# A change to a kernel

A Trainium2 kernel in raw Bass. Each change is traced through the code before it is run; then its result is given, and at the end why.

## The inputs

From the reference program:

~~~python
kernel_name = 'mk_macaron_d2_jaxref_r8_a8c8f8'
~~~

The reference program's inputs, by name, type and shape:

~~~text
L0_attn_x: float32 [1, 2048, 128]
L0_attn_Wq: float32 [128, 128]
L0_attn_Wk: float32 [128, 128]
L0_attn_Wv: float32 [128, 128]
L0_attn_Wo: float32 [128, 128]
L0_ffn_Wr: float32 [8, 128]
L0_ffn_We: float32 [8, 128, 128]
L1_attn_Wq: float32 [128, 128]
L1_attn_bq: float32 [128]
L1_attn_Wk: float32 [128, 128]
L1_attn_bk: float32 [128]
L1_attn_Wv: float32 [128, 128]
L1_attn_bv: float32 [128]
L1_attn_Wo: float32 [128, 128]
L1_attn_bo: float32 [128]
L1_ffn_Wr: float32 [128, 8]
L1_ffn_br: float32 [8]
L1_ffn_W1: float32 [8, 128, 512]
L1_ffn_b1: float32 [8, 512]
L1_ffn_W2: float32 [8, 512, 128]
L1_ffn_b2: float32 [8, 128]
~~~

## The kernel

This version passes the check below. Parts that the changes do not touch are left out, as marked.

~~~python
from contextlib import ExitStack
import concourse.bass as bass
from concourse import mybir
F32 = mybir.dt.float32
BF16 = mybir.dt.bfloat16
I32 = mybir.dt.int32
U32 = mybir.dt.uint32
ALU = mybir.AluOpType
ACT = mybir.ActivationFunctionType
AX = mybir.AxisListType
P = 128
D = 128
N = 2048
T = N // P
BANK = 512
NC = N // BANK
TC = BANK // P
EPS = 1e-5
E = 8
CAP = int(N * 2 / E * 1.5) + 1
BIG = 3.0e38
LA_EPS = 1e-6
H = 16
HD = D // H
HID = 512
HC = HID // P
W1_COLS = HID + HC
NT = N // P + E
SCALE = float(HD) ** -0.5
LAYERS = ["top2", "linear", "top2", "top1", "softmax", "top1"]
GH = 4
UNITS = (H // GH) * NC
TERMS = 9
KROWS = TERMS * HD
KFULL = KROWS + 2
PAD_FROM = KROWS // 32 * 32
KEY_TILES = N // P
STEPS = KEY_TILES * GH
RING = 8
SLOTS = GH * TC * 2
AHEAD = 8
def macaron(nc, x_in, wq0, wk0, wv0, wo0, wr0, we0, wq1, bq1, wk1, bk1, wv1, bv1, wo1, bo1,
            wr1, br1, w11, b11, w21, b21, out):
    with ExitStack() as ctx:
        def sb(name, shape, dt=F32):
            return ctx.enter_context(nc.sbuf_tensor(name, shape, dt))
        def sem(name):
            return ctx.enter_context(nc.semaphore(name))
        X = sb("X", [P, N])
        XN = sb("XN", [P, N])
        XT = sb("XT", [P, N])
# ... lines 52 to 57 left out
        QKV_BIAS = sb("QKV_BIAS", [P, 3])
# ... lines 59 to 63 left out
        ident = sb("ident", [P, P])
# ... lines 65 to 68 left out
        steps128 = sb("steps128", [P, E * T])
        tile_no = sb("tile_no", [P, NT * E])
        ones8 = sb("ones8", [P, E])
        zeros = sb("zeros", [P, D])
        stats = sb("stats", [P, T * 6])
        small = sb("small", [P, 12 * T])
        route = sb("route", [P, 7 * T * E])
        mask = sb("mask", [P, (T + 1) * E], BF16)
        gate = sb("gate", [P, T * E])
        dest = sb("dest", [P, T], U32)
        tile_expert = sb("tile_expert", [P, NT], I32)
        plan = sb("plan", [P, 8 * E])
        plan_big = sb("plan_big", [P, NT * E])
        arena = sb("arena", [P, 16384])
        probs = sb("probs", [P, RING * BANK])
        osb = sb("osb", [P, UNITS * BANK])
        VCUR = sb("VCUR", [P, 2 * KEY_TILES * GH * 32])
        VALL = XN
        psum = ctx.enter_context(nc.psum_tensor("psum", [P, 8 * BANK], F32))
        def bank(b, n=1):
            return psum[:, b * BANK:(b + n) * BANK]
        sorted_in = nc.dram_tensor("sorted_in", [NT * P, D], F32, kind="Internal").ap()
        sorted_out = nc.dram_tensor("sorted_out", [NT * P, D], F32, kind="Internal").ap()
        q_dram = nc.dram_tensor("q_parts", [H, 3, HD, N], BF16, kind="Internal").ap()
        k_dram = nc.dram_tensor("k_parts", [3, D, N], BF16, kind="Internal").ap()
        def col(i, n=T):
            return small[:, i * T:i * T + n]
        def te(i):
            return route[:, i * T * E:(i + 1) * T * E].rearrange("p (t e) -> p t e", e=E)
        def over_experts(ap, m=T):
            return ap.unsqueeze(2).broadcast_to([P, m, E])
        x_loaded = [sem(f"x_loaded{c}") for c in range(NC)]
        consts_done = sem("consts_done")
        w_router = sem("w_router")
        w_top2 = sem("w_top2")
        w_linear = sem("w_linear")
        w_top1 = sem("w_top1")
        w_softmax = sem("w_softmax")
        zero_rows_done = sem("zero_rows_done")
        out_stored = sem("out_stored")
        CONSTS = 23
        stats_done, moments, var_ready, std_ready, normed, turned, xt_ready = (
            sem(n) for n in ("stats_done", "moments", "var_ready", "std_ready", "normed", "turned", "xt_ready"))
        offset_ready, normed_too = sem("offset_ready"), sem("normed_too")
        MOMENTS = 7
        def wait_normed(eng, s, tiles):
            eng.wait_ge(normed, s["k"] * (T // 2) + min(tiles, T // 2))
            if tiles > T // 2:
                eng.wait_ge(normed_too, s["k"] * (T // 2) + tiles - T // 2)
        def layer_sems(k, kind):
# ... lines 119 to 125 left out
                          "v_done", "kv_sum", "kv_blocks", "num_ready", "den_free", "norm_chain",
                          "o_ready", "o_turned", "ot_ready", "out_ready", "added"]
            if kind == "top1":
                names += ["rows_scattered", "bias_in", "t1_done", "xs_ready", "w1_ready", "b2_ready", "h_done",
                          "bias_done", "gelu_done", "y_done", "y_ready", "added"]
                names += [f"rows_gathered{c}" for c in range(NC)]
                names += [f"xs_in{u}" for u in range(4)] + [f"ys_out{u}" for u in range(4)]
            if kind == "softmax":
                names += ["proj_raw", "part1", "rest1", "part2", "part3", "parts_out",
# ... lines 135 to 139 left out
        S = [layer_sems(k, kind) for k, kind in enumerate(LAYERS)]
        def wait_x(eng, k, t):
            if k == 0:
                eng.wait_ge(x_loaded[t // TC], 16)
            elif S[k - 1]["kind"] == "top2":
                eng.wait_ge(S[k - 1]["added_too"], 8 * (t // 4 + 1))
                if t >= 2:
                    eng.wait_ge(S[k - 1]["added"], 16 * ((t + 2) // 4))
            elif S[k - 1]["kind"] == "top1":
                eng.wait_ge(S[k - 1]["added"], t + 1)
            else:
                eng.wait_ge(S[k - 1]["added"], t // TC + 1)
        def norm_vector(vec, s):
            st = stats[:, :].rearrange("p (t s) -> p t s", s=6)
            mean_even, m2_even, mean_odd, m2_odd = st[:, :, 1], st[:, :, 2], st[:, :, 4], st[:, :, 5]
            mean_sum, mean_dif, m2, mean, dif2, dvar, var, std, rstd, offset = (col(i) for i in range(10))
            for t in range(T):
                wait_x(vec, s["k"], t)
                nc.vector.bn_stats(st[:, t, :], X[:, t * P:(t + 1) * P]).then_inc(stats_done, 1)
            vec.wait_ge(stats_done, s["k"] * T + T)
            nc.vector.tensor_tensor(mean_sum, mean_even, mean_odd, ALU.add).then_inc(moments, 1)
            nc.vector.tensor_tensor(mean_dif, mean_even, mean_odd, ALU.subtract).then_inc(moments, 1)
            nc.vector.tensor_tensor(m2, m2_even, m2_odd, ALU.add).then_inc(moments, 1)
            vec.wait_ge(moments, s["k"] * MOMENTS + 2)
            nc.vector.tensor_tensor(dif2, mean_dif, mean_dif, ALU.mult).then_inc(moments, 1)
            nc.vector.tensor_scalar(mean, mean_sum, 0.5, None, ALU.mult).then_inc(moments, 1)
            vec.wait_ge(moments, s["k"] * MOMENTS + 4)
            nc.vector.scalar_tensor_tensor(out=dvar, in0=dif2, scalar=D / 4, in1=m2, op0=ALU.mult,
                                           op1=ALU.add).then_inc(moments, 1)
            vec.wait_ge(moments, s["k"] * MOMENTS + 6)
            nc.vector.tensor_scalar(var, dvar, 1.0 / D, EPS, ALU.mult, ALU.add).then_inc(var_ready, 1)
            vec.wait_ge(std_ready, s["k"] + 1)
            nc.vector.reciprocal(rstd, std).then_inc(moments, 1)
            vec.wait_ge(moments, s["k"] * MOMENTS + 7)
            nc.vector.scalar_tensor_tensor(out=offset, in0=mean, scalar=-1.0, in1=rstd, op0=ALU.mult,
                                           op1=ALU.mult).then_inc(offset_ready, 1)
            for t in range(T // 2):
                nc.vector.tensor_scalar(XN[:, t * P:(t + 1) * P], X[:, t * P:(t + 1) * P], mean[:, t:t + 1],
                                        rstd[:, t:t + 1], ALU.subtract, ALU.mult).then_inc(normed, 1)
        def norm_scalar(act, s):
            act.wait_ge(var_ready, s["k"] + 1)
            nc.scalar.activation(col(7), col(6), ACT.Sqrt).then_inc(std_ready, 1)
            rstd, offset = col(8), col(9)
            act.wait_ge(offset_ready, s["k"] + 1)
            for t in range(T // 2, T):
                nc.scalar.activation(XN[:, t * P:(t + 1) * P], X[:, t * P:(t + 1) * P], ACT.Identity,
                                     bias=offset[:, t:t + 1], scale=rstd[:, t:t + 1]).then_inc(normed_too, 1)
            for c in range(NC):
                act.wait_ge(turned, s["k"] * NC + c + 1)
                nc.scalar.activation(XT[:, c * BANK:(c + 1) * BANK], bank(c), ACT.Copy).then_inc(xt_ready, 1)
        def warm_up(n):
            for _ in range(n):
                nc.tensor.matmul(bank(0), ones[:, :], ones[:, :].unsqueeze(1).broadcast_to([P, BANK // P, P]),
                                 start=True, stop=True)
        def norm_tensor(pe, s):
            pe.wait_ge(consts_done, CONSTS)
            pe.wait_ge(stats_done, s["k"] * T + T - 3)
            warm_up(8)
            for c in range(NC):
                wait_normed(pe, s, TC * (c + 1))
                for i in range(TC):
                    t = c * TC + i
                    mm = nc.tensor.transpose(psum[:, t * P:(t + 1) * P], XN[:, t * P:(t + 1) * P], ident[:, :])
                mm.then_inc(turned, 1)
        LG = bank(6)[:, 0:T * E]
        RANK = bank(7)[:, 0:(T + 1) * E]
# ... lines 206 to 215 left out
        def ranks_tensor(pe, s):
            pe.wait_ge(s["mask_ready"], 1)
            nc.tensor.matmul(RANK, upper[:, :], mask[:, :], start=True, stop=False)
            for d in range(1, T + 1):
                mm = nc.tensor.matmul(RANK[:, d * E:], ones[:, :], mask[:, 0:(T + 1 - d) * E],
                                      start=False, stop=(d == T))
            mm.then_inc(s["ranks_ready"], 1)
# ... lines 223 to 235 left out
        ADD_ORDER = [(e, 2) for e in range(E // 2)]
# ... lines 237 to 305 left out
        def weighted_at(i, u, first_expert, experts):
            return arena[:, bass.ds(i * (2 * E * D) + (u * E * D + first_expert * D), experts * D)]
# ... lines 308 to 338 left out
        QF = arena[:, 0:N]
        KF = arena[:, N:2 * N]
        VF = arena[:, 2 * N:2 * N + T * (D + 1)].rearrange("p (t d) -> p t d", d=D + 1)
        la = 3 * N + 64
        QNEG = arena[:, la:la + 2 * BANK]
        KNEG = arena[:, la + 2 * BANK:la + 4 * BANK]
        KV = arena[:, la + 4 * BANK:la + 4 * BANK + D + H]
        DEN = arena[:, la + 5 * BANK:la + 5 * BANK + 2 * TC * H]
        ON = arena[:, la + 6 * BANK:la + 8 * BANK]
        ONT = arena[:, la + 8 * BANK:la + 10 * BANK]
# ... lines 349 to 384 left out
            def turn(c):
                pe.wait_ge(s["o_ready"], 2 * (c + 1))
                if c >= 1:
                    pe.wait_ge(s["ot_ready"], c)
                for i in range(TC):
                    at = (c % 2) * BANK + i * P
                    mm = nc.tensor.transpose(bank(5)[:, i * P:(i + 1) * P], ON[:, at:at + P], ident[:, :])
                mm.then_inc(s["o_turned"], 1)
# ... lines 393 to 418 left out
                def k_raw(n):
                    return bank(6 + n % 2).rearrange("p (i x) -> p i x", i=2)[:, :, 0:D]
                def k_neg(n):
                    return KNEG[:, (n % 2) * BANK:(n % 2) * BANK + 2 * D].rearrange("p (i x) -> p i x", i=2)
# ... lines 423 to 480 left out
                nc.scalar.activation(ONT[:, (c % 2) * BANK:(c % 2 + 1) * BANK], bank(5), ACT.Copy).then_inc(s["ot_ready"], 1)
        B2 = arena[:, 0:E * D]
        o = E * D
        XS_IN = [arena[:, o + u * P:o + (u + 1) * P] for u in range(4)]
        o += 4 * P
        XS = [arena[:, o + u * P:o + (u + 1) * P] for u in range(2)]
        o += 2 * P
        YS = [arena[:, o + u * D:o + (u + 1) * D] for u in range(4)]
        HB = [probs[:, u * HID:(u + 1) * HID] for u in range(2)]
        HG = [probs[:, (2 + u) * HID:(3 + u) * HID] for u in range(2)]
# ... lines 491 to 494 left out
        YG = XT
        def sorted_steps(eng, step):
            for j in range(6):
                step(j, j % 4, True, j)
            with eng.Fori(0, (NT - 8) // 4) as i:
                for j in range(6, 10):
                    step(i * 4 + j, j % 4, False, None)
            for j in range(NT - 2, NT + 1):
                step(j, j % 4, True, j)
        def expert_of(eng, j):
            where = tile_expert[0:1, j:j + 1] if isinstance(j, int) else tile_expert[0:1, bass.ds(j, 1)]
            return eng.value_load(where, min_val=0, max_val=E - 1)
        def top1_tensor(pe, s):
# ... lines 508 to 512 left out
            def step(j, u, static, at):
                def exists(lag):
                    return not static or 0 <= at - lag < NT
                def back(lag):
                    return not static or at - lag >= 0
                if exists(-1):
                    v = (u + 1) % 4
                    xs_in = (s["xs_in0"], s["xs_in1"], s["xs_in2"], s["xs_in3"])[v]
                    pe.wait_ge(xs_in, 4 * (j + 1 - v) + 16)
                    if back(1):
                        pe.wait_ge(s["xs_ready"], j)
                    nc.tensor.transpose(bank(v % 2)[:, 0:P], XS_IN[v], ident[:, :]).then_inc(s["t1_done"], 1)
                if exists(0):
                    pe.wait_ge(s["xs_ready"], j + 1)
                    pe.wait_ge(s["w1_ready"], j + 1)
                    if back(2):
                        pe.wait_ge(s["bias_done"], j - 1)
                    for c in range(HC):
                        mm = nc.tensor.matmul(bank(2 + u % 2)[:, c * P:(c + 1) * P], W1S[u % 2][:, c * P:(c + 1) * P],
                                              XS[u % 2], start=True, stop=True)
                    mm.then_inc(s["h_done"], 1)
                if exists(1):
                    v = (u + 3) % 4
                    e = expert_of(pe, j - 1)
                    pe.wait_ge(s["gelu_done"], j)
                    if back(3):
                        pe.wait_ge(s["y_ready"], j - 2)
                    for c in range(HC):
                        mm = nc.tensor.matmul(bank(6 + v % 2)[:, 0:D], HG[v % 2][:, c * P:(c + 1) * P],
                                              W2[:, bass.ds(e * HID + c * D, D)], start=(c == 0),
                                              stop=(c == HC - 1))
                    mm.then_inc(s["y_done"], 1)
            pe.wait_ge(s["rows_scattered"], 16 * T)
            warm_up(8)
            pe.wait_ge(s["xs_in0"], 16)
            nc.tensor.transpose(bank(0)[:, 0:P], XS_IN[0], ident[:, :]).then_inc(s["t1_done"], 1)
            sorted_steps(pe, step)
        def top1_vector(vec, s):
            norm_vector(vec, s)
            L, first, work, ranked = te(0), te(2), te(4), te(5)
            top, work_max, slot = col(0), col(2), col(3)
            vec.wait_ge(s["logits_ready"], 1)
            vec.wait_ge(w_top1, 16 * 5)
            nc.vector.tensor_tensor(L, LG.rearrange("p (t e) -> p t e", e=E),
                                    BR1[:, :].unsqueeze(1).broadcast_to([P, T, E]), ALU.add).then_inc(s["routing"], 1)
            vec.wait_ge(s["routing"], 1)
            n = pick(vec, s, 1, L, top, first, work, work_max)
# ... lines 560 to 587 left out
            ended = small[:, 4 * T:4 * T + NT]
            nc.vector.tensor_reduce(ended, before, AX.X, ALU.add).then_inc(s["routing"], 1)
            vec.wait_ge(s["routing"], n + 10)
            nc.vector.tensor_scalar(tile_expert[:, :], ended, float(E - 1), None, ALU.min).then_inc(s["gate_ready"], 1)
            vec.wait_ge(s["gate_ready"], 2)
            def rows_out(j, v):
                nc.vector.tensor_copy(XS[v % 2], bank(v % 2)[:, 0:P]).then_inc(s["xs_ready"], 1)
            def step(j, u, static, at):
                def exists(lag):
                    return not static or 0 <= at - lag < NT
                def back(lag):
                    return not static or at - lag >= 0
                if exists(-1):
                    v = (u + 1) % 4
                    vec.wait_ge(s["t1_done"], j + 2)
                    if back(1):
                        vec.wait_ge(s["h_done"], j)
                    rows_out(j + 1, v)
                if exists(0):
                    vec.wait_ge(s["h_done"], j + 1)
                    vec.wait_ge(s["w1_ready"], j + 1)
                    if back(2):
                        vec.wait_ge(s["gelu_done"], j - 1)
                    hidden = bank(2 + u % 2).rearrange("p (c n) -> p c n", c=HC)
                    bias = W1S[u % 2][:, HID:].unsqueeze(2).broadcast_to([P, HC, P])
                    nc.vector.tensor_tensor(HB[u % 2].rearrange("p (c n) -> p c n", c=HC), hidden, bias,
                                            ALU.add).then_inc(s["bias_done"], 1)
                if exists(1):
                    v = (u + 3) % 4
                    vec.wait_ge(s["y_done"], j)
                    vec.wait_ge(s["b2_ready"], j)
                    if back(5):
                        ys_out = (s["ys_out0"], s["ys_out1"], s["ys_out2"], s["ys_out3"])[v]
                        vec.wait_ge(ys_out, 4 * (j - 1 - v))
                    nc.vector.tensor_tensor(YS[v], bank(6 + v % 2)[:, 0:D], B2S[v],
                                            ALU.add).then_inc(s["y_ready"], 1)
            vec.wait_ge(s["t1_done"], 1)
            rows_out(0, 0)
            sorted_steps(vec, step)
            for t in range(T):
                if t % TC == 0:
                    vec.wait_ge(s[f"rows_gathered{t // TC}"], 16 * TC)
                x_tile = X[:, t * P:(t + 1) * P]
                nc.vector.scalar_tensor_tensor(out=x_tile, in0=YG[:, t * P:(t + 1) * P], scalar=0.5, in1=x_tile,
                                               op0=ALU.mult, op1=ALU.add).then_inc(s["added"], 1)
        def top1_scalar(act, s):
            norm_scalar(act, s)
            def weights_out(j, v):
                e = expert_of(act, j)
                nc.scalar.activation(W1S[v % 2], W1[:, bass.ds(e * W1_COLS, W1_COLS)], ACT.Copy).then_inc(s["w1_ready"], 1)
                nc.scalar.activation(B2S[v % 4], B2[:, bass.ds(e * D, D)], ACT.Copy).then_inc(s["b2_ready"], 1)
            def step(j, u, static, at):
                def exists(lag):
                    return not static or 0 <= at - lag < NT
                def back(lag):
                    return not static or at - lag >= 0
                if exists(-1):
                    if back(1):
                        act.wait_ge(s["h_done"], j)
                        act.wait_ge(s["bias_done"], j)
                    if back(3):
                        act.wait_ge(s["y_ready"], j - 2)
                    weights_out(j + 1, u + 1)
                if exists(0):
                    act.wait_ge(s["bias_done"], j + 1)
                    if back(2):
                        act.wait_ge(s["y_done"], j - 1)
                    nc.scalar.activation(HG[u % 2], HB[u % 2], ACT.Gelu).then_inc(s["gelu_done"], 1)
            act.wait_ge(s["gate_ready"], 2)
            act.wait_ge(w_top1, 16 * 5)
            act.wait_ge(s["bias_in"], 16)
            weights_out(0, 0)
            sorted_steps(act, step)
        def top1_gpsimd(pool, s):
            pool.wait_ge(s["gate_ready"], 1)
            wait_normed(pool, s, T)
            pool.wait_ge(zero_rows_done, 16 * NT)
            for before in S[:s["k"]]:
                if before["kind"] == "top1":
                    pool.wait_ge(before["t1_done"], NT)
            for t in range(T):
                nc.gpsimd.indirect_dma_start(sorted_in[:, :], bass.IndirectOffsetOnAxis(dest[:, t:t + 1], 0),
                                             XN[:, t * P:(t + 1) * P], None
                                             ).then_inc(s["rows_scattered"], 16)
            for u in range(4):
                pool.wait_ge(s[f"ys_out{u}"], 16 * (NT // 4))
            pool.wait_ge(s["logits_ready"], 1)
            for t in range(T):
                nc.gpsimd.indirect_dma_start(YG[:, t * P:(t + 1) * P], None, sorted_out[:, :],
                                             bass.IndirectOffsetOnAxis(dest[:, t:t + 1], 0)
                                             ).then_inc(s[f"rows_gathered{t // TC}"], 16)
        def top1_sync(sp, s):
            wait_x(sp, s["k"], T - 1)
            sp.dma_start(B2, b21.partition_broadcast(P)).then_inc(s["bias_in"], 16)
            sp.wait_ge(s["rows_scattered"], 16 * T)
            xs_in = (s["xs_in0"], s["xs_in1"], s["xs_in2"], s["xs_in3"])
            for u in range(4):
                sp.dma_start(XS_IN[u], sorted_in[u * P:(u + 1) * P, :]).then_inc(xs_in[u], 16)
            ys_out = (s["ys_out0"], s["ys_out1"], s["ys_out2"], s["ys_out3"])
            with sp.Fori(1, NT // 4) as i:
                for u in range(4):
                    sp.wait_ge(s["t1_done"], i * 4 + (u - 3))
                    sp.dma_start(XS_IN[u], sorted_in[bass.ds(i * (4 * P) + u * P, P), :]).then_inc(xs_in[u], 16)
                    sp.wait_ge(s["y_ready"], i * 4 + (u - 3))
                    sp.dma_start(sorted_out[bass.ds(i * (4 * P) + (u - 4) * P, P), :], YS[u]).then_inc(ys_out[u], 16)
            for u in range(4):
                sp.wait_ge(s["y_ready"], NT - 3 + u)
                sp.dma_start(sorted_out[(NT - 4 + u) * P:(NT - 3 + u) * P, :], YS[u]).then_inc(ys_out[u], 16)
        GCOLS = GH * 2 * N
        QS = arena[:, 0:GCOLS // 2].bitcast(BF16)
        KS = arena[:, GCOLS // 2:GCOLS].bitcast(BF16)
        PARTS = [osb[:, i * 3 * N // 2:(i + 1) * 3 * N // 2].bitcast(BF16) for i in range(2)]
        REST = probs
        vcur = VCUR[:, :].rearrange("p (b t h c) -> p b t h c", b=2, t=KEY_TILES, h=GH)
        VHALF = KEY_TILES * GH * 32
# ... lines 703 to 706 left out
        AO = XN
        AOT = XT
        recips = sb("recips", [P, 2 * GH * TC])
        def side_of(n):
            return 1 - n // NC
        def parts_of(n):
            c = n % NC
            return PARTS[side_of(n)].rearrange("p (a n) -> p a n", a=3)[:, :, c * BANK:(c + 1) * BANK]
        def rest_of(n):
            return REST[:, (n % 2) * BANK:(n % 2 + 1) * BANK]
        def bias_of(n):
            return QKV_BIAS[:, side_of(n):side_of(n) + 1]
        def q_at(u):
            return (u & 7) * (GH * BANK)
        def k_at(u):
            return ((u >> 2) & 1) * N
        def cols(buf, rows, base, at, n):
            if isinstance(at, int):
                return buf[0:rows, base + at:base + at + n]
            return buf[0:rows, bass.ds(at + base, n)]
        def cols_from(rows, at, n):
            return rows[:, at:at + n] if isinstance(at, int) else rows[:, bass.ds(at, n)]
        def turn_on_tensor(pe, s, u, more):
            pe.wait_ge(s["max_ready"], u + 1)
            if more:
                pe.wait_ge(s["max_read"], (u + 1) * SLOTS + 1)
            nc.tensor.transpose(bank(3)[0:GH * TC, 0:P], minus_max[:, :], ident[:, :]).then_inc(s["max_turned"], 1)
        HEAD_IN = 16 * (3 + 1)
        REST_IN = 16 * (NC - 1) * GH
        GROUP_IN = 16 * (3 + NC) * GH
        def group_in(u):
            return (u >> 2) * GROUP_IN + REST_IN
# ... lines 739 to 759 left out
        OUT_STEPS = GH + 1
        def turn_outputs(pe, s, c, g):
            n = c * GH + g
            pe.wait_ge(s["o_bank_free"], g * NC + c + 2)
            if n >= 2:
                pe.wait_ge(s["o_scaled"], n - 1)
            for i in range(TC):
                at = (g * NC + c) * BANK + i * P
                mm = nc.tensor.transpose(bank(3 + n % 2)[:, i * P:(i + 1) * P], osb[:, at:at + P], ident[:, :])
            mm.then_inc(s["o_turned"], 1)
        def turn_heads(pe, s, c):
            pe.wait_ge(s["o_scaled"], (c + 1) * GH)
            if c >= 1:
                pe.wait_ge(s["a_ready"], c)
            for i in range(TC):
                t = c * TC + i
                mm = nc.tensor.transpose(bank(5)[:, i * P:(i + 1) * P], AO[:, t * P:(t + 1) * P], ident[:, :])
            mm.then_inc(s["a_turned"], 1)
# ... lines 778 to 786 left out
        def output_step(pe, s, at):
            c, g = at // OUT_STEPS, at % OUT_STEPS
            if g == 1 and c >= 1:
                project_chunk(pe, s, c - 1)
            if g == 0 and c >= 1:
                turn_heads(pe, s, c - 1)
            if g < GH and c < NC:
                turn_outputs(pe, s, c, g)
# ... lines 795 to 826 left out
            def values(n, kt, parity):
                pe.wait_ge(s["exp_done"], n * STEPS + GH * (kt + 1))
                if kt == 0:
                    pe.wait_ge(s["v_cur"], n + 1)
                    pe.wait_ge(s["o_bank_free"], n + 1)
                for j in range(GH):
                    slot = (kt * GH + j) % RING
                    mm = nc.tensor.matmul(bank(7)[32 * j:32 * j + 32, :], vcur[:, parity, kt, j, :],
                                          probs[:, slot * BANK:(slot + 1) * BANK], start=(kt == 0),
                                          stop=(kt == KEY_TILES - 1))
                mm.then_inc(s["pv_done"], 1)
# ... lines 838 to 884 left out
        def softmax_vector(vec, s):
# ... lines 886 to 898 left out
            def read_max(u, slot):
                if slot == 0 and not (isinstance(u, int) and u == 0):
                    vec.wait_ge(s["max_ready"], u)
                vec.wait_ge(s["max_raw"], u * SLOTS + (slot + 1))
                nc.vector.tensor_reduce(halves[:, slot:slot + 1], bank(3 + 2 * (slot % 2), 2), AX.X,
                                        ALU.max).then_inc(s["max_read"], 1)
            def join_halves(u):
                vec.wait_ge(s["max_read"], (u + 1) * SLOTS)
                nc.vector.tensor_reduce(minus_max[:, :], halves[:, :].rearrange("p (m h) -> p m h", h=2), AX.X,
                                        ALU.max, negate=True).then_inc(s["max_ready"], 1)
            def split_shift(u):
                vec.wait_ge(s["max_turned"], u + 1)
                if not (isinstance(u, int) and u == 0):
                    vec.wait_ge(s["shift_in"], u * 32)
                nc.vector.tensor_copy(shift_parts[:, 0:P], bank(3)[0:GH * TC, 0:P]).then_inc(s["rest1"], 1)
                vec.wait_ge(s["rest1"], 2 * NC + u + 1)
                nc.vector.tensor_tensor(shift_parts[:, P:2 * P], bank(3)[0:GH * TC, 0:P], shift_parts[:, 0:P],
                                        ALU.subtract).then_inc(s["shift_split"], 1)
# ... lines 917 to 936 left out
            for c in range(NC):
                if c == 1:
                    vec.wait_ge(s["bo_added"], T)
                for g in range(H // GH):
# ... lines 941 to 949 left out
                    nc.vector.tensor_tensor(ao[:, :, g, :, :], turned[:, :, :, 0:HD],
                                            r.unsqueeze(3).broadcast_to([P, TC, GH, HD]), ALU.mult).then_inc(s["o_scaled"], 1)
            add_chunk(vec, s, NC - 1)
        def add_chunk(vec, s, c):
            vec.wait_ge(s["out_ready"], c + 1)
            x_chunk = X[:, c * BANK:(c + 1) * BANK]
            nc.vector.tensor_tensor(x_chunk, bank(6), x_chunk, ALU.add).then_inc(s["added"], 1)
        def softmax_scalar(act, s):
            norm_scalar(act, s)
            for n in range(2 * NC + 1):
                if n < 2 * NC:
                    act.wait_ge(s["proj_raw"], n + 1)
                    nc.scalar.activation(parts_of(n)[:, 0, :], bank(4 + n % 2), ACT.Identity,
                                         bias=bias_of(n)).then_inc(s["part1"], 1)
                if n >= 1:
                    act.wait_ge(s["rest1"], n)
                    nc.scalar.activation(parts_of(n - 1)[:, 1, :], rest_of(n - 1), ACT.Copy).then_inc(s["part2"], 1)
            for c in range(NC):
                act.wait_ge(s["v_raw"], c + 1)
                nc.scalar.activation(VALL[:, c * BANK:(c + 1) * BANK], bank(6 + c % 2),
                                     ACT.Copy).then_inc(s["v_all"] if c < NC - 1 else s["o_bank_free"], 1)
            def keep_outputs(n):
                act.wait_ge(s["pv_done"], (n + 1) * KEY_TILES)
                to = osb[:, n * BANK:(n + 1) * BANK] if isinstance(n, int) else osb[:, bass.ds(n * BANK, BANK)]
                nc.scalar.activation(to, bank(7), ACT.Copy).then_inc(s["o_bank_free"], 1)
            def unit(n, last):
                first = isinstance(n, int) and n == 0
                for i in range(STEPS):
                    kt = i // GH
                    act.wait_ge(s["score_ready"], n * STEPS + (i + 1))
                    if i % GH == 0 and not (first and kt < RING // GH):
                        act.wait_ge(s["pv_done"], n * KEY_TILES + (kt - RING // GH + 1))
                    slot = i % RING
                    nc.scalar.activation(probs[:, slot * BANK:(slot + 1) * BANK], bank(i % 3), ACT.Exp,
                                         scale=SCALE).then_inc(s["exp_done"], 1)
                    if i == GH - 1 and not first:
                        keep_outputs(n - 1)
                    if last and i % GH == GH - 1 and kt % OUT_STEPS == 0 and kt > 0:
                        heads_out(kt // OUT_STEPS - 1)
            def heads_out(c):
                act.wait_ge(s["a_turned"], c + 1)
                nc.scalar.activation(AOT[:, c * BANK:(c + 1) * BANK], bank(5), ACT.Identity,
                                     bias=QKV_BIAS[:, 2:3]).then_inc(s["a_ready"], 1)
            nc.scalar.activation(warm_exp[:, :], ones8[:, :], ACT.Exp).then_inc(s["exp_loaded"], 1)
            act.wait_ge(s["part3"], 2 * NC)
            unit(0, False)
            with act.Fori(1, UNITS - 1) as n:
                unit(n, False)
            unit(UNITS - 1, True)
            keep_outputs(UNITS - 1)
            heads_out(NC - 1)
# ... lines 1001 to 1039 left out
            def load_k(g, j, done):
                for i in range(3):
                    rows = slice(i * 3 * HD, (i + 1) * 3 * HD)
                    part = bass.AP(k_dram.tensor, (i * D + (g * GH + j) * HD) * N, [[0, 3], [N, HD], [1, N]])
                    at = j * 2 * N + (g % 2) * N
                    sp.dma_start(KS[rows, at:at + N], part).then_inc(done, 16)
            def load_q(g, j, c, done):
                at = (((g % 2) * NC + c) * GH + j) * BANK
                head = bass.AP(q_dram.tensor, (g * GH + j) * 3 * HD * N + c * BANK, [[0, 3], [N, 3 * HD], [1, BANK]])
                sp.dma_start(QS[0:KROWS, at:at + BANK], head).then_inc(done, 16)
            def load_heads(g, heads):
                for j in heads:
                    load_k(g, j, s["group_in"])
                    for c in range(NC):
                        load_q(g, j, c, s["group_in"])
            def put_shift(u, place):
                sp.wait_ge(s["shift_split"], u + 1)
                for part in range(2):
                    row = KROWS + part
                    sp.dma_start(cols_from(QS[row:row + 1, :], place * (GH * BANK), GH * BANK),
                                 shift_parts[:, part * P:(part + 1) * P]).then_inc(s["shift_in"], 16)
# ... lines 1061 to 1095 left out
        def _(sp):
# ... lines 1097 to 1114 left out
            for i, b in enumerate((bq1, bk1, bv1)):
                sp.dma_start(QKV_BIAS[:, i:i + 1], b).then_inc(w_softmax, 16)
            sp.dma_start(BO1[:, :], bo1.partition_broadcast(P)).then_inc(w_softmax, 16)
            sp.wait_ge(consts_done, CONSTS)
            for j in range(NT):
                sp.dma_start(sorted_in[j * P:(j + 1) * P, :], zeros[:, :]).then_inc(zero_rows_done, 16)
            for s in S:
                if s["kind"] == "top1":
                    top1_sync(sp, s)
# ... lines 1124 to 1126 left out
            for c in range(NC):
                wait_x(sp, len(LAYERS), (c + 1) * TC - 1)
                sp.dma_start(out_rows[:, c * TC:(c + 1) * TC, :], X3[:, c * TC:(c + 1) * TC, :]).then_inc(out_stored, 16)
            sp.wait_ge(out_stored, 16 * NC)
        @block.gpsimd
        def _(pool):
            nc.gpsimd.memset(ident[:, :], 0.0).then_inc(consts_done, 1)
            nc.gpsimd.memset(upper[:, :], 1.0).then_inc(consts_done, 1)
            nc.gpsimd.memset(ones[:, :], 1.0).then_inc(consts_done, 1)
            nc.gpsimd.memset(block_diag[:, :], 1.0).then_inc(consts_done, 1)
            nc.gpsimd.memset(ones8[:, :], 1.0).then_inc(consts_done, 1)
            nc.gpsimd.memset(zeros[:, :], 0.0).then_inc(consts_done, 1)
            nc.gpsimd.memset(mask[:, T * E:], 0.0).then_inc(consts_done, 1)
            for e in range(E):
                nc.gpsimd.memset(desc[:, :].rearrange("p (t e) -> p t e", e=E)[:, :, e:e + 1],
                                 float(E - e)).then_inc(consts_done, 1)
            pool.wait_ge(consts_done, 15)
            nc.gpsimd.affine_select(out=ident[:, :], in_=ident[:, :], compare_op=ALU.not_equal, fill=1.0, base=0,
                                    pattern=[[-1, P]], channel_multiplier=1).then_inc(consts_done, 1)
            nc.gpsimd.affine_select(out=upper[:, :], in_=upper[:, :], compare_op=ALU.is_gt, fill=0.0, base=0,
                                    pattern=[[1, P]], channel_multiplier=-1).then_inc(consts_done, 1)
            blocks = block_diag[:, :].rearrange("p (h d) -> p h d", d=HD)
            nc.gpsimd.affine_select(out=blocks, in_=blocks, compare_op=ALU.is_ge, fill=0.0, base=0,
                                    pattern=[[-HD, H], [0, HD]], channel_multiplier=1).then_inc(consts_done, 1)
            pool.wait_ge(consts_done, 18)
            nc.gpsimd.affine_select(out=blocks, in_=blocks, compare_op=ALU.is_ge, fill=0.0, base=HD - 1,
                                    pattern=[[HD, H], [0, HD]], channel_multiplier=-1).then_inc(consts_done, 1)
            iota_a = route[:, 0:E * T].bitcast(I32)
            iota_b = plan_big[:, :].bitcast(I32)
            nc.gpsimd.iota(iota_a.rearrange("p (e j) -> p e j", e=E), [[0, E], [P, T]], base=0,
                           channel_multiplier=0).then_inc(consts_done, 1)
            nc.gpsimd.iota(iota_b.rearrange("p (j e) -> p j e", e=E), [[1, NT], [0, E]], base=0,
                           channel_multiplier=0).then_inc(consts_done, 1)
            pool.wait_ge(consts_done, 21)
            nc.gpsimd.tensor_copy(steps128[:, :], iota_a).then_inc(consts_done, 1)
            nc.gpsimd.tensor_copy(tile_no[:, :], iota_b).then_inc(consts_done, 1)
            for s in S:
                for later in S[s["k"]:]:
                    linears = [b["k"] for b in S[:later["k"]] if b["kind"] == "linear"]
                    if later["kind"] == "softmax" and s["k"] == max(linears, default=-1) + 1:
# ... lines 1167 to 1174 left out
        def _(pe):
            for s in S:
                tensor_of[s["kind"]](pe, s)
        @block.vector
        def _(vec):
            vec.wait_ge(consts_done, CONSTS)
            for s in S:
                vector_of[s["kind"]](vec, s)
        @block.scalar
        def _(act):
            for s in S:
                scalar_of[s["kind"]](act, s)
def kernel(L0_attn_x, L0_attn_Wq, L0_attn_Wk, L0_attn_Wv, L0_attn_Wo, L0_ffn_Wr, L0_ffn_We, L1_attn_Wq,
# ... lines 1188 to 1192 left out
    def a(x):
        return np.ascontiguousarray(x)
    def turned(x):
        return np.ascontiguousarray(np.asarray(x).T)
    def row(x):
        return np.ascontiguousarray(x).reshape(-1)
    def column(x):
        return np.ascontiguousarray(x).reshape(-1, 1)
# ... lines 1201 to 1210 left out
    args = [nc.dram_tensor(name, v.shape, mybir.dt.from_np(v.dtype), kind="ExternalInput").ap()
            for name, v in arrays.items()]
    out = nc.dram_tensor("out", (1, N, D), F32, kind="ExternalOutput").ap()
# ... lines 1214 to 1217 left out
~~~

## The check

Each version is built for the chip and then run in the instruction-level simulator with its race detector on. The run must end, and the outputs must be finite and agree with the reference within bounds. A version can fail by a data race, a semaphore race, a deadlock, NaN or inf, wrong values, a read of memory that it has not written, or a refusal by the build. The simulator fills memory that was never written with NaN and refuses most reads of bytes that still belong to an earlier tile.

## Change 1, to the kernel above

~~~diff
--- before.py
+++ after.py
@@ -24,6 +24,8 @@
 HD = D // H
 HID = 512
 HC = HID // P
+ROW = D + 1
+TOKENS_KEPT = 8
 W1_COLS = HID + HC
 NT = N // P + E
 SCALE = float(HD) ** -0.5
@@ -69,13 +71,15 @@
         steps128 = sb("steps128", [P, E * T])
         tile_no = sb("tile_no", [P, NT * E])
         ones8 = sb("ones8", [P, E])
-        zeros = sb("zeros", [P, D])
+        token_no = sb("token_no", [P, T + 1])
+        blank_row = sb("blank_row", [P, ROW])
         stats = sb("stats", [P, T * 6])
         small = sb("small", [P, 12 * T])
         route = sb("route", [P, 7 * T * E])
         mask = sb("mask", [P, (T + 1) * E], BF16)
         gate = sb("gate", [P, T * E])
         dest = sb("dest", [P, T], U32)
+        slot_token = sb("slot_token", [P, TOKENS_KEPT], U32)
         tile_expert = sb("tile_expert", [P, NT], I32)
         plan = sb("plan", [P, 8 * E])
         plan_big = sb("plan_big", [P, NT * E])
@@ -87,8 +91,9 @@
         psum = ctx.enter_context(nc.psum_tensor("psum", [P, 8 * BANK], F32))
         def bank(b, n=1):
             return psum[:, b * BANK:(b + n) * BANK]
-        sorted_in = nc.dram_tensor("sorted_in", [NT * P, D], F32, kind="Internal").ap()
-        sorted_out = nc.dram_tensor("sorted_out", [NT * P, D], F32, kind="Internal").ap()
+        sorted_in = {k: nc.dram_tensor(f"sorted_in{k}", [NT * P, ROW], F32, kind="Internal").ap()
+                     for k, kind in enumerate(LAYERS) if kind == "top1"}
+        y_dram = nc.dram_tensor("y_rows", [N + P, D], F32, kind="Internal").ap()
         q_dram = nc.dram_tensor("q_parts", [H, 3, HD, N], BF16, kind="Internal").ap()
         k_dram = nc.dram_tensor("k_parts", [3, D, N], BF16, kind="Internal").ap()
         def col(i, n=T):
@@ -106,7 +111,8 @@
         w_softmax = sem("w_softmax")
         zero_rows_done = sem("zero_rows_done")
         out_stored = sem("out_stored")
-        CONSTS = 23
+        y_in = [sem(f"y_in{c}") for c in range(NC)]
+        CONSTS = 26
         stats_done, moments, var_ready, std_ready, normed, turned, xt_ready = (
             sem(n) for n in ("stats_done", "moments", "var_ready", "std_ready", "normed", "turned", "xt_ready"))
         offset_ready, normed_too = sem("offset_ready"), sem("normed_too")
@@ -126,9 +132,8 @@
                           "v_done", "kv_sum", "kv_blocks", "num_ready", "den_free", "norm_chain",
                           "o_ready", "o_turned", "ot_ready", "out_ready", "added"]
             if kind == "top1":
-                names += ["rows_scattered", "bias_in", "t1_done", "xs_ready", "w1_ready", "b2_ready", "h_done",
+                names += ["rows_scattered", "bias_in", "t1_done", "xs_ready", "tokens_ready", "numbers_in", "w1_ready", "b2_ready", "h_done",
                           "bias_done", "gelu_done", "y_done", "y_ready", "added"]
-                names += [f"rows_gathered{c}" for c in range(NC)]
                 names += [f"xs_in{u}" for u in range(4)] + [f"ys_out{u}" for u in range(4)]
             if kind == "softmax":
                 names += ["proj_raw", "part1", "rest1", "part2", "part3", "parts_out",
@@ -149,6 +154,11 @@
                 eng.wait_ge(S[k - 1]["added"], t + 1)
             else:
                 eng.wait_ge(S[k - 1]["added"], t // TC + 1)
+        ROWS_AT = 2 * N
+        def xn_tile(s, t):
+            if s["kind"] == "top1":
+                return arena[:, ROWS_AT + t * ROW:ROWS_AT + t * ROW + D]
+            return XN[:, t * D:(t + 1) * D]
         def norm_vector(vec, s):
             st = stats[:, :].rearrange("p (t s) -> p t s", s=6)
             mean_even, m2_even, mean_odd, m2_odd = st[:, :, 1], st[:, :, 2], st[:, :, 4], st[:, :, 5]
@@ -174,7 +184,7 @@
             nc.vector.scalar_tensor_tensor(out=offset, in0=mean, scalar=-1.0, in1=rstd, op0=ALU.mult,
                                            op1=ALU.mult).then_inc(offset_ready, 1)
             for t in range(T // 2):
-                nc.vector.tensor_scalar(XN[:, t * P:(t + 1) * P], X[:, t * P:(t + 1) * P], mean[:, t:t + 1],
+                nc.vector.tensor_scalar(xn_tile(s, t), X[:, t * P:(t + 1) * P], mean[:, t:t + 1],
                                         rstd[:, t:t + 1], ALU.subtract, ALU.mult).then_inc(normed, 1)
         def norm_scalar(act, s):
             act.wait_ge(var_ready, s["k"] + 1)
@@ -182,7 +192,7 @@
             rstd, offset = col(8), col(9)
             act.wait_ge(offset_ready, s["k"] + 1)
             for t in range(T // 2, T):
-                nc.scalar.activation(XN[:, t * P:(t + 1) * P], X[:, t * P:(t + 1) * P], ACT.Identity,
+                nc.scalar.activation(xn_tile(s, t), X[:, t * P:(t + 1) * P], ACT.Identity,
                                      bias=offset[:, t:t + 1], scale=rstd[:, t:t + 1]).then_inc(normed_too, 1)
             for c in range(NC):
                 act.wait_ge(turned, s["k"] * NC + c + 1)
@@ -199,7 +209,7 @@
                 wait_normed(pe, s, TC * (c + 1))
                 for i in range(TC):
                     t = c * TC + i
-                    mm = nc.tensor.transpose(psum[:, t * P:(t + 1) * P], XN[:, t * P:(t + 1) * P], ident[:, :])
+                    mm = nc.tensor.transpose(psum[:, t * P:(t + 1) * P], xn_tile(s, t), ident[:, :])
                 mm.then_inc(turned, 1)
         LG = bank(6)[:, 0:T * E]
         RANK = bank(7)[:, 0:(T + 1) * E]
@@ -481,8 +491,8 @@
                 nc.scalar.activation(ONT[:, (c % 2) * BANK:(c % 2 + 1) * BANK], bank(5), ACT.Copy).then_inc(s["ot_ready"], 1)
         B2 = arena[:, 0:E * D]
         o = E * D
-        XS_IN = [arena[:, o + u * P:o + (u + 1) * P] for u in range(4)]
-        o += 4 * P
+        XS_IN = [arena[:, o + u * ROW:o + (u + 1) * ROW] for u in range(4)]
+        o += 4 * ROW
         XS = [arena[:, o + u * P:o + (u + 1) * P] for u in range(2)]
         o += 2 * P
         YS = [arena[:, o + u * D:o + (u + 1) * D] for u in range(4)]
@@ -501,6 +511,8 @@
                     step(i * 4 + j, j % 4, False, None)
             for j in range(NT - 2, NT + 1):
                 step(j, j % 4, True, j)
+        def nth_top1(s):
+            return LAYERS[:s["k"] + 1].count("top1")
         def expert_of(eng, j):
             where = tile_expert[0:1, j:j + 1] if isinstance(j, int) else tile_expert[0:1, bass.ds(j, 1)]
             return eng.value_load(where, min_val=0, max_val=E - 1)
@@ -521,7 +533,7 @@
                     pe.wait_ge(xs_in, 4 * (j + 1 - v) + 16)
                     if back(1):
                         pe.wait_ge(s["xs_ready"], j)
-                    nc.tensor.transpose(bank(v % 2)[:, 0:P], XS_IN[v], ident[:, :]).then_inc(s["t1_done"], 1)
+                    nc.tensor.transpose(bank(v % 2)[:, 0:P], XS_IN[v][:, 0:D], ident[:, :]).then_inc(s["t1_done"], 1)
                 if exists(0):
                     pe.wait_ge(s["xs_ready"], j + 1)
                     pe.wait_ge(s["w1_ready"], j + 1)
@@ -545,7 +557,7 @@
             pe.wait_ge(s["rows_scattered"], 16 * T)
             warm_up(8)
             pe.wait_ge(s["xs_in0"], 16)
-            nc.tensor.transpose(bank(0)[:, 0:P], XS_IN[0], ident[:, :]).then_inc(s["t1_done"], 1)
+            nc.tensor.transpose(bank(0)[:, 0:P], XS_IN[0][:, 0:D], ident[:, :]).then_inc(s["t1_done"], 1)
             sorted_steps(pe, step)
         def top1_vector(vec, s):
             norm_vector(vec, s)
@@ -592,6 +604,8 @@
             vec.wait_ge(s["gate_ready"], 2)
             def rows_out(j, v):
                 nc.vector.tensor_copy(XS[v % 2], bank(v % 2)[:, 0:P]).then_inc(s["xs_ready"], 1)
+                at = slice(j % TOKENS_KEPT, j % TOKENS_KEPT + 1) if isinstance(j, int) else bass.ds(j & (TOKENS_KEPT - 1), 1)
+                nc.vector.tensor_copy(slot_token[:, at], XS_IN[v][:, D:]).then_inc(s["tokens_ready"], 1)
             def step(j, u, static, at):
                 def exists(lag):
                     return not static or 0 <= at - lag < NT
@@ -626,7 +640,7 @@
             sorted_steps(vec, step)
             for t in range(T):
                 if t % TC == 0:
-                    vec.wait_ge(s[f"rows_gathered{t // TC}"], 16 * TC)
+                    vec.wait_ge(y_in[t // TC], 16 * nth_top1(s))
                 x_tile = X[:, t * P:(t + 1) * P]
                 nc.vector.scalar_tensor_tensor(out=x_tile, in0=YG[:, t * P:(t + 1) * P], scalar=0.5, in1=x_tile,
                                                op0=ALU.mult, op1=ALU.add).then_inc(s["added"], 1)
@@ -659,40 +673,42 @@
             weights_out(0, 0)
             sorted_steps(act, step)
         def top1_gpsimd(pool, s):
+            pool.wait_ge(stats_done, (s["k"] + 1) * T)
+            rows = arena[:, ROWS_AT:ROWS_AT + T * ROW].rearrange("p (t r) -> p t r", r=ROW)
+            nc.gpsimd.tensor_copy(rows[:, :, D:], token_no[:, 0:T].unsqueeze(2)).then_inc(s["numbers_in"], 1)
             pool.wait_ge(s["gate_ready"], 1)
+            pool.wait_ge(s["numbers_in"], 1)
             wait_normed(pool, s, T)
-            pool.wait_ge(zero_rows_done, 16 * NT)
-            for before in S[:s["k"]]:
-                if before["kind"] == "top1":
-                    pool.wait_ge(before["t1_done"], NT)
+            pool.wait_ge(zero_rows_done, 16 * len(sorted_in))
             for t in range(T):
-                nc.gpsimd.indirect_dma_start(sorted_in[:, :], bass.IndirectOffsetOnAxis(dest[:, t:t + 1], 0),
-                                             XN[:, t * P:(t + 1) * P], None
-                                             ).then_inc(s["rows_scattered"], 16)
-            for u in range(4):
-                pool.wait_ge(s[f"ys_out{u}"], 16 * (NT // 4))
-            pool.wait_ge(s["logits_ready"], 1)
-            for t in range(T):
-                nc.gpsimd.indirect_dma_start(YG[:, t * P:(t + 1) * P], None, sorted_out[:, :],
-                                             bass.IndirectOffsetOnAxis(dest[:, t:t + 1], 0)
-                                             ).then_inc(s[f"rows_gathered{t // TC}"], 16)
+                nc.gpsimd.indirect_dma_start(sorted_in[s["k"]], bass.IndirectOffsetOnAxis(dest[:, t:t + 1], 0),
+                                             rows[:, t, :], None).then_inc(s["rows_scattered"], 16)
+            ys_out = (s["ys_out0"], s["ys_out1"], s["ys_out2"], s["ys_out3"])
+            with pool.Fori(0, NT // TOKENS_KEPT) as i:
+                for u in range(TOKENS_KEPT):
+                    pool.wait_ge(s["tokens_ready"], i * TOKENS_KEPT + (u + 1))
+                    pool.wait_ge(s["y_ready"], i * TOKENS_KEPT + (u + 1))
+                    nc.gpsimd.indirect_dma_start(y_dram, bass.IndirectOffsetOnAxis(slot_token[:, u:u + 1], 0),
+                                                 YS[u % 4], None).then_inc(ys_out[u % 4], 16)
         def top1_sync(sp, s):
             wait_x(sp, s["k"], T - 1)
             sp.dma_start(B2, b21.partition_broadcast(P)).then_inc(s["bias_in"], 16)
             sp.wait_ge(s["rows_scattered"], 16 * T)
             xs_in = (s["xs_in0"], s["xs_in1"], s["xs_in2"], s["xs_in3"])
+            rows = sorted_in[s["k"]]
             for u in range(4):
-                sp.dma_start(XS_IN[u], sorted_in[u * P:(u + 1) * P, :]).then_inc(xs_in[u], 16)
-            ys_out = (s["ys_out0"], s["ys_out1"], s["ys_out2"], s["ys_out3"])
+                sp.dma_start(XS_IN[u], rows[u * P:(u + 1) * P, :]).then_inc(xs_in[u], 16)
             with sp.Fori(1, NT // 4) as i:
                 for u in range(4):
                     sp.wait_ge(s["t1_done"], i * 4 + (u - 3))
-                    sp.dma_start(XS_IN[u], sorted_in[bass.ds(i * (4 * P) + u * P, P), :]).then_inc(xs_in[u], 16)
-                    sp.wait_ge(s["y_ready"], i * 4 + (u - 3))
-                    sp.dma_start(sorted_out[bass.ds(i * (4 * P) + (u - 4) * P, P), :], YS[u]).then_inc(ys_out[u], 16)
+                    sp.wait_ge(s["tokens_ready"], i * 4 + (u - 3))
+                    sp.dma_start(XS_IN[u], rows[bass.ds(i * (4 * P) + u * P, P), :]).then_inc(xs_in[u], 16)
             for u in range(4):
-                sp.wait_ge(s["y_ready"], NT - 3 + u)
-                sp.dma_start(sorted_out[(NT - 4 + u) * P:(NT - 3 + u) * P, :], YS[u]).then_inc(ys_out[u], 16)
+                sp.wait_ge(s[f"ys_out{u}"], 16 * (NT // 4))
+            sp.wait_ge(s["logits_ready"], 1)
+            for c in range(NC):
+                sp.dma_start(YG[:, c * BANK:(c + 1) * BANK].rearrange("p (t d) -> p t d", d=D),
+                             y_dram[c * BANK:(c + 1) * BANK, :].rearrange("(t p) d -> p t d", p=P)).then_inc(y_in[c], 16)
         GCOLS = GH * 2 * N
         QS = arena[:, 0:GCOLS // 2].bitcast(BF16)
         KS = arena[:, GCOLS // 2:GCOLS].bitcast(BF16)
@@ -1116,8 +1132,9 @@
                 sp.dma_start(QKV_BIAS[:, i:i + 1], b).then_inc(w_softmax, 16)
             sp.dma_start(BO1[:, :], bo1.partition_broadcast(P)).then_inc(w_softmax, 16)
             sp.wait_ge(consts_done, CONSTS)
-            for j in range(NT):
-                sp.dma_start(sorted_in[j * P:(j + 1) * P, :], zeros[:, :]).then_inc(zero_rows_done, 16)
+            for rows in sorted_in.values():
+                sp.dma_start(rows.rearrange("(j p) c -> p j c", p=P),
+                             blank_row[:, :].unsqueeze(1).broadcast_to([P, NT, ROW])).then_inc(zero_rows_done, 16)
             for s in S:
                 if s["kind"] == "top1":
                     top1_sync(sp, s)
@@ -1135,7 +1152,7 @@
             nc.gpsimd.memset(ones[:, :], 1.0).then_inc(consts_done, 1)
             nc.gpsimd.memset(block_diag[:, :], 1.0).then_inc(consts_done, 1)
             nc.gpsimd.memset(ones8[:, :], 1.0).then_inc(consts_done, 1)
-            nc.gpsimd.memset(zeros[:, :], 0.0).then_inc(consts_done, 1)
+            nc.gpsimd.memset(blank_row[:, :], 0.0).then_inc(consts_done, 1)
             nc.gpsimd.memset(mask[:, T * E:], 0.0).then_inc(consts_done, 1)
             for e in range(E):
                 nc.gpsimd.memset(desc[:, :].rearrange("p (t e) -> p t e", e=E)[:, :, e:e + 1],
@@ -1157,9 +1174,13 @@
                            channel_multiplier=0).then_inc(consts_done, 1)
             nc.gpsimd.iota(iota_b.rearrange("p (j e) -> p j e", e=E), [[1, NT], [0, E]], base=0,
                            channel_multiplier=0).then_inc(consts_done, 1)
-            pool.wait_ge(consts_done, 21)
+            iota_c = route[:, E * T:E * T + T + 1].bitcast(I32)
+            nc.gpsimd.iota(iota_c, [[P, T + 1]], base=0, channel_multiplier=1).then_inc(consts_done, 1)
+            pool.wait_ge(consts_done, 22)
             nc.gpsimd.tensor_copy(steps128[:, :], iota_a).then_inc(consts_done, 1)
             nc.gpsimd.tensor_copy(tile_no[:, :], iota_b).then_inc(consts_done, 1)
+            nc.gpsimd.tensor_copy(token_no[:, :], iota_c).then_inc(consts_done, 1)
+            nc.gpsimd.tensor_copy(blank_row[:, D:], iota_c[:, T:]).then_inc(consts_done, 1)
             for s in S:
                 for later in S[s["k"]:]:
                     linears = [b["k"] for b in S[:later["k"]] if b["kind"] == "linear"]
~~~

### Trace

1. The hunks in order.
- Constants: ROW = 129, TOKENS_KEPT = 8.
- Buffers: `zeros` goes; `token_no` [128,17], `blank_row` [128,129] and `slot_token` [128,8] U32 come.
- DRAM: one `sorted_in` [3072,129] per top1 layer (k = 3, 5); one shared `y_dram` [2176,128]; `sorted_out` goes.
- Semaphores: `y_in` (4), `tokens_ready`, `numbers_in`; `rows_gathered*` goes; CONSTS 23 to 26.
- `xn_tile`: top1 normalised rows move from XN to arena columns 4096 to 6159, stride 129.
- `XS_IN` widens to 129 columns; the PE transposes read `[:, 0:D]`.
- `rows_out` also writes `slot_token[:, j%8]`.
- Pool: writes token numbers, scatters 129-wide rows, then scatters each YS tile to `y_dram` by token.
- SP: waits for tokens before refilling XS_IN, drops its YS stores, and loads YG from `y_dram` in four DMAs.
- Setup: one blank fill per `sorted_in`; a third iota and two copies.

2. Constant counts. Memsets 7 + 8 = 15, three selects make 18, the fourth 19, three iotas 22, four copies 26. This equals `CONSTS = 26`. `pool.wait_ge(consts_done, 22)` needs all earlier increments. `iota_c` is route columns 128 to 144, clear of `iota_a` at 0 to 127. The memset of `blank_row` is ordered before its column-D copy by the waits for 15 and 22. Column D of the blank row is 128*16 + p = 2048 + p, inside 2176 rows.

3. Semaphore total. Two layers lose 4 names each and gain 2 each, and 4 global ones are added: -8 + 4 + 4 = 0. The hardware count does not grow.

4. Arena extents. B2 ends at 1024, XS_IN at 1540, XS at 1796, YS at 2308. W1S and B2S are left out; two W1S of 516 and four B2S of 128 would end at 3852. That is under 4096, though their exact placement is unseen. The rows end at 4096 + 2064 = 6160 of 16384.

5. Is the arena free when rows are written? Vector normalises only after `wait_x` for all sixteen tiles; ScalarE waits `offset_ready`; Pool waits `stats_done` at (k+1)*16. After softmax, `added` reaches 4 only after `out_ready`, behind PE's last score matmuls. After top2, `wait_x` for t = 15 needs `added_too` 32 and `added` 64; the top2 arena readers are left out. `softmax_pads` is left out as well, so which arena rows it fills cannot be settled. The rows lie in QS, whose rows 0 to 71 are reloaded by `load_q` and 72 to 73 by `put_shift`, so lost padding in QS is harmless on the printed loads.

6. Are the scattered rows complete? Pool writes `rows[:, :, D:]` and increments `numbers_in`; before the DMA it waits `numbers_in` 1 and `wait_normed(pool, s, T)`. `zero_rows_done` reaches 32 for two fills, matching `16 * len(sorted_in)`. Each layer has its own `sorted_in`, so the removed wait on the earlier layer's `t1_done` protected a reuse that no longer exists.

7. XS_IN reuse. SP, i = 1, u = 0, waits `t1_done` 1 and `tokens_ready` 1: tile 0 transposed and its token column copied. Middle i = 3, u = 2: both at 11, tile 10. Last i = 5, u = 3: both at 20, tile 19. Vector reads column D after `t1_done`, which PE increments behind its `xs_in` wait, so the load is ordered before the copy.

8. Can `slot_token` be overwritten too early? Tile 8 writes column 0 in step 7. Step 5 waited `ys_out0 >= 4*(5-1-0) = 16`, meaning tile 0's scatter landed. In general `rows_out(j+1)` reuses tile j-7's column, and step j-2 waited on that tile. The last, tile 23 in step 22, reuses tile 15, waited in step 20. Closed by `vec.wait_ge(ys_out, 4 * (j - 1 - v))`. The same wait leaves only one scatter in flight per `ys_out` semaphore, so no counts mix.

9. Pool loop values. `Fori(0, 3)` by eight: i = 0, u = 0 waits 1 and 1; i = 1, u = 3 waits 12; i = 2, u = 7 waits 24 and 24. Each `ys_out` gains 6 * 16 = 96, equal to `16 * (NT // 4)`. No cycle appears: y_ready for tile j+5 needs only tile j's scatter, which Pool issues on y_ready j+1. The operands are legal: U32 offsets in SBUF, data in SBUF, destination DRAM.

10. YG load. SP waits all four `ys_out` at 96 and `logits_ready`, then reads rows c*512 to c*512+511, with token t*128+p going to partition p, tile t. That matches `token_no`. The y_in targets are 16 for k = 3 and 32 for k = 5. The shared `y_dram` is rewritten at k = 5 only after k = 3's `y_in` passed through `added` and the softmax layer. Every real token occupies one slot, so rows 0 to 2047 are written.

11. Do the scatters of different tiles touch the same bytes? Real tokens are unique. Padding is not: every unfilled slot at partition p of any tile keeps token number 2048 + p. One DMA names each such row once, but tiles j and j+1 can name the same one. With 2048 tokens in 3072 slots there are 1024 padding slots over 128 padding rows, so rows must repeat across tiles. The tiles after the last used one are entirely padding and each writes all of rows 2048 to 2175.

12. Is there an order between two such writes? Pool issues tile 22 after `y_ready` 23 and tile 23 after `y_ready` 24, with no wait on `ys_out` between. Vector's y_ready for tile 23 waits only for tile 19's scatter. Thus up to four tiles' scatters may be open. Under the Trainium skill's DMA page, two DMAs on the same engine or queue are not ordered in their writes; only the completion semaphore orders them. At least one tile is always entirely padding: eight experts need at most 16 + 7 = 23 tiles. So tile 23 writes all padding rows, and tiles 20 to 22 are unordered with it; any padding in them collides. With a typical split several tail tiles are blank, and the overlap is then certain.

13. Does this alter values? Padding rows are never read: SP reads rows below 2048 only. The data written is finite, the expert output of a zero row. The overlap is a write against a write in DRAM, harmless to the result but unordered. The earlier scatters into `sorted_in` had many DMAs open too, but on distinct rows, so they do not answer this case. Whether the detector resolves indirect rows by address is not shown.

14. Weighing. Ring depth, counts, arena extents and the YG load close on printed lines. The open place is the repeated padding row of `y_dram`, written by neighbouring scatters with only a wait five tiles back. It meets the definition of a data race, and nothing earlier fails. The forecast is a data race in the Pool scatter loop of layer 3, with real doubt because the bytes are never consumed and the detector may not resolve them.

Verdict before the run: it fails with a data race (chance of passing: 43 in 100).

### Result

The version failed with a data race.

~~~text
RaceCondition: Single-core race (core 0)
WRITE(y_rows) without proper synchronization with prior op WRITE(y_rows) that updates L3_ys_out1 to 16, but this WRITE only waited on L3_ys_out1 >= 0. Both are SDMA packets (numbered per (queue, engine) ring, over the whole run, in the order their producers registered them): prior is packet #17 on SWDGE queue 0 (qPoolDynamic) engine 9; current is packet #19 on SWDGE queue 0 (qPoolDynamic) engine 9: same ring (engine 9), but no packet from #17 up to (not including) #19 carries DMB or WB, and a bit on the later packet itself orders nothing before it. Remedy: DMB or WB on the earlier packet (or o [cut]
Prior Instruction I-760 :  PL DMACopy out=[dt.float32@y_rows_set:[[128, 2176], [1, 128]]] in=[dt.float32@arena_set+1924:[[16384, 128], [1, 128]], dt.uint32@slot_token_set+1:[[8, 128], [1, 1]], R[Pool_last_index_758]] queue=qPoolDynamic mode=Copy oob_is_err=True cce_op=AluOpType.bypass single_packet=False ant_dge_precooked=False  update:S[L3_ys_out1]+=16
Current Instruction I-774 :  PL DMACopy out=[dt.float32@y_rows_set:[[128, 2176], [1, 128]]] in=[dt.float32@arena_set+2180:[[16384, 128], [1, 128]], dt.uint32@slot_token_set+3:[[8, 128], [1, 1]], R[Pool_last_index_772]] queue=qPoolDynamic mode=Copy oob_is_err=True cce_op=AluOpType.bypass single_packet=False ant_dge_precooked=False  update:S[L3_ys_out3]+=16
~~~

## Trying a fix

Steps 11 and 12 found this: I-760 scatters tile 1 (`YS[1]`, `slot_token` column 1, `L3_ys_out1` to 16), I-774 tile 3. Both write `y_rows` on engine 9, waiting for `L3_ys_out1 >= 0` only. The remedy text is cut. Each scatter needs its predecessor's completion.

~~~diff
--- before.py
+++ after.py
@@ -689,4 +689,5 @@
                     pool.wait_ge(s["tokens_ready"], i * TOKENS_KEPT + (u + 1))
                     pool.wait_ge(s["y_ready"], i * TOKENS_KEPT + (u + 1))
+                    pool.wait_ge(ys_out[(u + 3) % 4], i * 32 + 16 * ((u + 3) // 4))
                     nc.gpsimd.indirect_dma_start(y_dram, bass.IndirectOffsetOnAxis(slot_token[:, u:u + 1], 0),
                                                  YS[u % 4], None).then_inc(ys_out[u % 4], 16)
~~~

Each scatter now follows the full completion of the one before, so repeated padding rows are written in order. The targets are 32i for u = 0, 32i + 16 for u = 1 to 4 and 32i + 32 for u = 5 to 7; all count issued scatters, so no cycle forms. Totals stay 96, and both top1 layers share the loop. The remaining risk is a hidden fault after tile 3 or in layer 5, around left-out arena users. Chance of passing: 84 in 100.

The patched version passed the check.

The run confirms that chaining the scatters ends the reported race and hides no second one; the patched version was not run on a chip. The race is cured with more order than needed: neighbouring scatters no longer overlap, even where every row is real. The try's "Each scatter needs its predecessor's completion" is too strict: only scatters that can be open together and name a common row need an order. Another way is to give tiles that can be open together filler rows of their own. Column D of `blank_row` would then have to differ by tile, and `y_dram` would need more than its 128 spare rows. The cause's "waiting for `L3_ys_out1 >= 0` only" is false of both: the message says it of I-774 alone.

## Why change 1 failed

Within one ring a later packet's write is not ordered after an earlier packet's write, and across engines nothing is ordered. The Trainium skill's page on DMA leaves only the completion semaphore between two such writes. Before the change each YS tile was stored to its own 128 rows of `sorted_out`, so open stores never met. With the change, unfilled slots at one partition name the same row in every tile.

A chip would not be harmed in its results: these are plain copies, and SP reads only rows 0 to 2047. Only the checker objects.

The trace in hindsight. The forecast was right. Steps 11 and 12 decided it.

Step 9 is false in "y_ready for tile j+5 needs only tile j's scatter": step 5 of the Vector loop makes tile 4 and waits for tile 0, so it is tile j+4, and `y_done` and `b2_ready` are needed too. Step 14 is false in "a wait five tiles back": it is four, as step 12 has with tiles 23 and 19.

Step 12 followed the tail tiles, while the check met the race near the front. Step 13's doubt is settled. The sixteen scatters into `sorted_in`, open together on distinct rows, pass in the patched version, so the detector goes by the rows named. It reports shared rows even though they are never read. Step 4's W1S and B2S placement and step 5's top2 readers and padding rested on left-out lines; the patched version passed with all of them unchanged.

To carry over. When a scatter by index gains filler entries, list the rows that the fillers of different DMAs name, and check that any two DMAs open together share none, even if those rows are never read.
